# A change to a kernel

A Trainium2 kernel in raw Bass. Each change is traced through the code before it is run; then its result is given, and at the end why.

## The inputs

From the reference program:

~~~python
kernel_name = 'mk_macaron_d4_jaxref_r8_9ecdd6'
~~~

The reference program's inputs, by name, type and shape:

~~~text
L0_attn_x: float32 [4, 512, 128]
L0_attn_wq: float32 [128, 128]
L0_attn_bq: float32 [128]
L0_attn_wu: float32 [128, 128]
L0_attn_bu: float32 [128]
L0_ffn_router_w: float32 [128, 8]
L0_ffn_w0_kernel: float32 [8, 128, 688]
L0_ffn_w1_kernel: float32 [8, 128, 688]
L0_ffn_wo_kernel: float32 [8, 688, 128]
L1_attn_attention_mask: int32 [4, 512]
L1_attn_Wk: float32 [128, 128]
L1_attn_bk: float32 [128]
L1_attn_Wka: float32 [128, 128]
L1_attn_bka: float32 [128]
L1_attn_Wv: float32 [128, 128]
L1_attn_bv: float32 [128]
L1_attn_gamma: float32 [128]
L1_attn_beta: float32 [128]
L1_ffn_w1_w: float32 [512, 128]
L1_ffn_w1_s: float32 [512]
L1_ffn_w2_w: float32 [512, 128]
L1_ffn_w2_s: float32 [512]
L1_ffn_h1_w: float32 [512, 512]
L1_ffn_h1_s: float32 [512]
L1_ffn_h2_w: float32 [512, 512]
L1_ffn_h2_s: float32 [512]
L1_ffn_w3_w: float32 [128, 512]
L1_ffn_w3_s: float32 [128]
L2_attn_Wq: float32 [128, 128]
L2_attn_bq: float32 [128]
L2_attn_Wk: float32 [128, 128]
L2_attn_bk: float32 [128]
L2_attn_Wv: float32 [128, 128]
L2_attn_bv: float32 [128]
L2_attn_Wo: float32 [128, 128]
L2_attn_bo: float32 [128]
L2_ffn_Wr: float32 [128, 8]
L2_ffn_br: float32 [8]
L2_ffn_W_up: float32 [4, 128, 341]
L2_ffn_b_up: float32 [4, 341]
L2_ffn_W_down: float32 [8, 341, 128]
L2_ffn_b_down: float32 [8, 128]
L3_attn_w_q: float32 [128, 128]
L3_attn_w_k: float32 [128, 128]
L3_attn_w_v: float32 [128, 128]
L3_attn_w_o: float32 [128, 128]
L3_ffn_Wr: float32 [128, 8]
L3_ffn_br: float32 [8]
L3_ffn_W1: float32 [8, 128, 512]
L3_ffn_b1: float32 [8, 512]
L3_ffn_W2: float32 [8, 512, 256]
L3_ffn_b2: float32 [8, 256]
L3_ffn_W3: float32 [8, 256, 128]
L3_ffn_b3: float32 [8, 128]
~~~

## The kernel

This version passes the check below. Parts that the changes do not touch are left out, as marked.

~~~python
from contextlib import ExitStack
import numpy as np
import concourse.bass as bass
from concourse import mybir
ALU = mybir.AluOpType
ACT = mybir.ActivationFunctionType
F32 = mybir.dt.float32
BF16 = mybir.dt.bfloat16
F32R = mybir.dt.float32r
I32 = mybir.dt.int32
U32 = mybir.dt.uint32
X = mybir.AxisListType.X
EPS = 1e-5
NT = 16
CHUNKS = 4
# ... lines 16 to 23 left out
    def tick(self, *key):
        self.n += 1
        self.value[key] = self.n
        return self.sem, 1
# ... lines 28 to 31 left out
    def at(self, *key):
        return self.sem, self.value[key] if self.counted else 1
    def now(self):
        return self.sem, self.n
# ... lines 36 to 38 left out
    def wait_ge(self, sem, value):
        if value and self.passed.get(sem.name, 0) < value:
            self.passed[sem.name] = value
            self.e.wait_ge(sem, value)
# ... lines 43 to 46 left out
    def __init__(self, pe, act, dve, pool, sp, banks=None, free=None):
        self.pe, self.act, self.dve, self.pool, self.sp = pe, act, dve, pool, sp
        self.banks, self.free = banks, free
class Pre:
    def __init__(self, sp, buf, pe=None, act=None, dve=None, pool=None, late=None, issue=None, route=None, early=None, halve_act=None, halve_pool=None):
        nothing = lambda q: None
        none = lambda q, c: None
        self.sp, self.buf, self.route = sp, buf, route
        self.early, self.halve_act, self.halve_pool = (f or none for f in (early, halve_act, halve_pool))
        self.pe, self.act, self.dve, self.pool, self.late, self.issue = (f or nothing for f in (pe, act, dve, pool, late, issue))
# ... lines 57 to 62 left out
def build(nc, ins, out):
    ctx = ExitStack()
    with ctx:
        signals = []
        def signal(name):
            signals.append(Signal(ctx.enter_context(nc.semaphore(name))))
            return signals[-1]
        sb = lambda n, s, d=F32: ctx.enter_context(nc.sbuf_tensor(n, s, d))
        wide = [ctx.enter_context(nc.psum_tensor(f"bank{i}", [128, 1024], F32))[:, :] for i in range(4)]
        bank = [wide[i // 2][:, i % 2 * 512:i % 2 * 512 + 512] for i in range(8)]
        x = sb("x", [128, NT, 128])
        def pair(name, shape):
            at = nc.sbuf_base
            return sb(name, shape), nc.alloc_sbuf_tensor_at(name + "r", [128, 2048], F32R, offset=at)[:, :]
        XN, XNr = zip(*[pair(f"xn{i}", [128, NT, 128]) for i in range(2)])
        XT, XTr = zip(*[pair(f"xT{i}", [128, 2048]) for i in range(2)])
        cf = sb("cf", [128, CONST_F.shape[1]])
# ... lines 80 to 86 stand in the diff
            size = -(-n * (2 if dt == BF16 else 4) // 64) * 64
            a = nc.sbuf_base
            for lo, hi in sorted(mem["used"]):
                if a < hi and a + size > lo:
                    a = hi
# ... lines 92 to 99 left out
        def fine(name, n):
            return take(name + "h", n, F32R), take(name + "l", n, F32R)
        def part(pair, *at):
            return [z[at] for z in pair]
        def cF(name):
            a, b = CF_AT[name]
            return cf[:, a:b]
# ... lines 107 to 109 left out
        ident, iota = cF("ident"), cF("iota")
        identb, tri, onesb = cB("ident"), cB("tri"), cB("ones")
        te3 = lambda z: z.rearrange("p (t e) -> p t e", e=8)
        bc8 = lambda z: z.unsqueeze(2).to_broadcast([128, NT, 8])
# ... lines 114 to 116 left out
        x_in = [signal(f"x_in{c}") for c in range(CHUNKS)]
        pre_in = [signal("pre_in0"), signal("pre_in1")]
# ... lines 119 to 125 stand in the diff
        mask_set, rank, slot_set, one_hot, dispatched = (signal(n) for n in ("mask_set", "rank", "slot_set", "one_hot", "dispatched"))
        up_done, gelu_set, down_done, y_done = (signal(n) for n in ("up_done", "gelu_set", "down_done", "y_done"))
        def transpose(e, o, i):
            p = i.shape[0]
# ... lines 130 to 167 stand in the diff
            q.wait_ge(*const_in.at())
            q.wait_ge(*xn_set.at(m, c))
            for j in range(4):
                a = transpose(q.e, p[:, j * 128:(j + 1) * 128], XN[m % 2][:, 4 * c + j, :])
            a.then_inc(*feat.tick(m, c))
        def features_act(q, m, c, stage):
            q.wait_ge(*feat.at(m, c))
            q.e.copy(XT[m % 2][:, c * 512:(c + 1) * 512], bank[stage.banks[c]]).then_inc(*xt_set.tick(m, c))
        def finish_pe(q, m, c, stage, pre):
# ... lines 177 to 208 stand in the diff
                q.e.dma_start(o_dram[:, 4 * c:4 * c + 4, :], x[:, 4 * c:4 * c + 4, :]).then_inc(*out_done.land())
        def begin_pe(q, m, stage, pre):
            e = q.e
            if m == 4:
                return
            if pre.route is not None:
# ... lines 215 to 221 stand in the diff
                    for t in range(4 * c, 4 * c + 4):
                        a = e.matmul(bank[stage.banks["logits"]][:, t * 8:t * 8 + 8], XT[m % 2][:, t * 128:(t + 1) * 128],
                                     pre.route, start=True, stop=True)
            if pre.route is not None:
# ... lines 226 to 244 stand in the diff
            if between is not None:
                between(q)
            q.wait_ge(stage_end.sem, 5 * (m + 1))
        def router_dve(q, n, lg, raw, tmp, mx):
# ... lines 249 to 251 left out
            e.tensor_tensor(tmp, lg, bc8(mx), ALU.subtract).then_inc(*step.tick("shifted", n))
# ... lines 253 to 257 left out
            e.tensor_tensor(raw, tmp, bc8(mx), ALU.mult).then_inc(*step.tick())
            q.wait_ge(*step.now())
        def router_act(q, n, tmp):
            q.wait_ge(*step.at("shifted", n))
            q.e.activation(tmp, tmp, ACT.Exp, bias=0.0, scale=1.0).then_inc(*exp_set.tick(n))
        def argmax_dve(q, v, m, mx, tmp, vm):
# ... lines 264 to 268 left out
            e.tensor_tensor(tmp, tmp, te3(cF("ridx")), ALU.mult).then_inc(*step.tick())
# ... lines 270 to 280 left out
        def pre_l0(m):
# ... lines 282 to 284 left out
            xn = XN[m % 2][:, :, :].rearrange("p t n -> p (t n)")
            hi, lo = XNr[1 - m % 2], XTr[1 - m % 2]
            part = lambda z, c: z[:, c * 512:(c + 1) * 512]
            def halve_act(q, c):
                q.wait_ge(*xn_set.at(m, c))
                q.e.copy(part(hi, c), part(xn, c)).then_inc(*x_hi.tick(m, c))
            def halve_pool(q, c):
                q.wait_ge(*x_hi.at(m, c))
                q.e.tensor_tensor(part(lo, c), part(xn, c), part(hi, c).bitcast(F32), ALU.subtract).then_inc(*x_lo.tick(m, c))
            return Pre(sp, (hi, lo), route=rw, halve_act=halve_act, halve_pool=halve_pool)
        def l0_ffn(n, pre, prepare):
# ... lines 296 to 456 left out
            def act(q):
# ... lines 458 to 478 left out
                def up(i, f):
# ... lines 480 to 483 left out
                    e.activation(qr[(6 * i + f) % 4][0:fn, :], up_bank(i, f)[0][0:fn, :], ACT.Gelu_apprx_tanh, bias=0.0,
                                 scale=1.0).then_inc(*gelu_set.tick(n, i, f))
# ... lines 486 to 529 left out
                def chain(a):
                    a.then_inc(*step.tick())
                    q.wait_ge(*step.now())
# ... lines 533 to 632 left out
            def pool(q):
                e = q.e
                def split_in(i, k):
                    w, low = w_in[i % 3][k]
                    q.wait_ge(*w_hi.at(n, i, k))
                    e.tensor_tensor(low, w, wh[i % 2][k].bitcast(F32), ALU.subtract).then_inc(*w_lo.tick(n, i, k))
                def split_out(i):
                    w, low = w_out[i % 2]
                    q.wait_ge(*w_hi.at(n, i, "out"))
                    e.tensor_tensor(low[:, 0:640], w[:, 0:640], woh[i % 2][:, 0:640].bitcast(F32), ALU.subtract)
                    e.tensor_tensor(low[0:48, 640:], w[0:48, 640:], woh[i % 2][0:48, 640:].bitcast(F32),
                                    ALU.subtract).then_inc(*w_lo.tick(n, i, "out"))
                def high(i, f):
# ... lines 646 to 651 left out
                e.memset(G[:, :, 8:32], 0.0).then_inc(*w_lo.tick(n, "pad"))
                split_in(0, 0)
                split_in(0, 1)
                for i in range(8):
                    high(i, 0)
                    high(i, 1)
                    if i + 1 < 8:
                        split_in(i + 1, 0)
                    high(i, 2)
                    if i + 1 < 8:
                        split_in(i + 1, 1)
                    split_out(i)
# ... lines 664 to 669 stand in the diff
                e = q.e
                def load_in(i):
# ... lines 672 to 675 left out
                    w0, w1 = (ins[f"L0_ffn_w{k}_kernel"][i] for k in range(2))
                    e.dma_start(w_in[i % 3][0][0][:, 0:FH], w0).then_inc(*in_load[i % 2].land(n, i))
                    e.dma_start(w_in[i % 3][0][0][:, FH:FH + 64], w1[:, FH - 64:FH]).then_inc(*in_load[i % 2].land(n, i))
                    e.dma_start(w_in[i % 3][1][0], w1[:, 0:640]).then_inc(*in_load[i % 2].land(n, i))
# ... lines 680 to 707 left out
        def pre_l1(m):
            w3, sc, s3 = take("w3_", 512), take("sc", 16).rearrange("p (a f) -> p a f", a=4), take("s3_", 128)
            size = {"w1": 512, "w2": 512, "h1": 2048, "h2": 2048}
            both = {s: twin(s + "_", size[s]) for s in size}
            raw = {s: both[s][0] for s in size}
            W = {s: (take(s + "h", size[s], F32R), both[s][1]) for s in size}
            v4 = lambda z: z.rearrange("p (k n) -> p k n", k=4)
            def sp(q):
                e = q.e
                for s in ("w1", "w2"):
                    e.dma_start(raw[s], ins[s + "T"]).then_inc(*pre_in[m % 2].land(m))
                for s in ("h1", "h2"):
                    e.dma_start(v4(raw[s]), ins[s + "T"].rearrange("(k p) n -> p k n", p=128)).then_inc(*pre_in[m % 2].land(m))
                for i, s in enumerate(("w1_s", "w2_s", "h1_s", "h2_s")):
# ... lines 722 to 737 stand in the diff
            w3, sc, s3, W = pre.buf
            xx = [fine("xx", 512) for _ in range(2)]
            hr = [fine("h", 2048) for _ in range(3)]
# ... lines 741 to 744 left out
            steps = [("up", 0), ("h1", 0)]
            for c in range(CHUNKS):
                steps += [("up", c + 1)] * (c + 1 < CHUNKS) + [("h2", c)] + [("h1", c + 1)] * (c + 1 < CHUNKS) + [("down", c)]
# ... lines 748 to 751 left out
            quick = [(s, c, f) for s, c in steps if s in ("up", "h1") for f in range(4)]
            q_at, q_before = turns(quick, 3)
            refills = [(s, c) for s, c in steps if s in ("up", "h1")]
            h_at, h_before = turns(refills, 3)
            wcol = lambda s, o: part(W[s], slice(None), slice(o, o + 128))
            hcol = lambda i, k: part(hr[i], slice(None), slice(k * 512, (k + 1) * 512))
            gone = {"a": gelu_set, "b": l1_q, "h1": gelu_set, "h2": gelu_set, "down": step}
            def pe(q):
                e = q.e
                def claim(use):
                    if before[use]:
# ... lines 763 to 769 stand in the diff
                        mm3(e, p, wcol("w1", f * 128), xx[c % 2]).then_inc(*up_done.tick(n, c, f))
# ... lines 771 to 777 stand in the diff
                        for k in range(4):
                            q.wait_ge(*(l1_h.at(n, c, k) if s == "h1" else l1_g.at(n, c, k)))
                            a = mm3(e, p, wcol(s, k * 512 + f * 128), hcol(i, k), start=(k == 0), stop=(k == 3))
                        a.then_inc(*l1_mid.tick(n, s, c, f))
                def down(c):
                    for j in range(4):
                        p = claim(("down", c, j))
                        for k in range(4):
                            q.wait_ge(*gelu_set.at(n, "h2", c, k))
                            a = e.matmul(p[:, 0:128], last[c % 2][:, k, j * 128:(j + 1) * 128], w3[:, k, :], start=(k == 0), stop=(k == 3))
# ... lines 788 to 796 left out
            def act(q):
                e = q.e
                def halve_x(c):
                    if c >= 2:
                        q.wait_ge(*l1_b.at(n, c - 2, 3))
                    e.copy(xx[c % 2][0], xT[:, c * 512:(c + 1) * 512]).then_inc(*x_hi.tick(n, c))
                def claim(s, c, f):
# ... lines 804 to 807 left out
                def refill(s, c):
                    b = h_before[s, c]
                    if b:
                        q.wait_ge(*l1_mid.at(n, "h1" if b[0] == "up" else "h2", b[1], 3))
                    return hr[h_at[s, c]][0]
                def up(c):
                    for f in range(4):
                        t = claim("up", c, f)
                        q.wait_ge(*up_done.at(n, c, f))
                        e.activation(t, bank[place["a", c, f]], ACT.Silu, bias=0.0, scale=sc[:, 0, f:f + 1]).then_inc(*gelu_set.tick(n, "a", c, f))
                        h = refill("up", c)
                        q.wait_ge(*l1_q.at(n, "b", c, f))
                        e.copy(h[:, f * 512:(f + 1) * 512], t).then_inc(*l1_h_hi.tick(n, c, f))
                    if c + 1 < CHUNKS:
                        halve_x(c + 1)
                def h1(c):
# ... lines 824 to 830 left out
                def h2(c):
                    for f in range(4):
# ... lines 833 to 835 left out
                        e.activation(last[c % 2][:, f, :], bank[place["h2", c, f]], ACT.Gelu, bias=0.0,
                                     scale=sc[:, 3, f:f + 1]).then_inc(*gelu_set.tick(n, "h2", c, f))
# ... lines 838 to 847 left out
            def dve(q):
# ... lines 849 to 866 left out
                def h1(c):
# ... lines 868 to 905 left out
        w4_turn, w4_xt, key_mm, key_set = (signal(n) for n in ("w4_turn", "w4_xt", "key_mm", "key_set"))
        kk_set, pool_set, back_turn = signal("kk_set"), signal("pool_set"), signal("back_turn")
        def pre_l1_attn(m):
            wk, wka, wv, cols = take("wk", 128), take("wka", 128), take("wv", 128), take("cols", 5)
            vals, kw, kk = (take(s, 2048) for s in ("vals", "kw", "kk"))
            keys = [take("keys", 512) for _ in range(2)]
            xn, xT = XN[m % 2], XT[m % 2]
# ... lines 913 to 918 left out
            def sp(q):
                for o, s in ((wk, "WkT1"), (wka, "WkaT1"), (wv, "WvT1")):
                    q.e.dma_start(o, ins[s]).then_inc(*pre_in[m % 2].land(m))
                for i, s in enumerate(("gamma", "beta", "bk", "bka", "bv")):
                    q.e.dma_start(cols[:, i:i + 1], ins["L1_attn_" + s].rearrange("(p a) -> p a", a=1)).then_inc(*pre_in[m % 2].land(m))
            def claim(q, use):
                b = before[use]
                if b:
                    q.wait_ge(*{"x": w4_xt, "k": key_set, "v": key_set, "w": key_set, "o": xsum}[b[0]].at(
                        *((m + 1, b[1]) if b[0] == "o" else b)))
# ... lines 929 to 942 stand in the diff
                p = claim(q, ("k", c))
                q.wait_ge(*w4_xt.at("x", c))
                q.e.matmul(p, wk, xT[:, s], start=True, stop=True).then_inc(*key_mm.tick("k", c))
                p = claim(q, ("v", c))
                q.e.matmul(p, wv, xT[:, s], start=True, stop=True).then_inc(*key_mm.tick("v", c))
                p = claim(q, ("w", c))
                q.wait_ge(*key_set.at("k", c))
                q.e.matmul(p, wka, keys[c % 2], start=True, stop=True).then_inc(*key_mm.tick("w", c))
            def project_act(q, c):
                s = slice(c * 512, (c + 1) * 512)
# ... lines 953 to 956 left out
                q.e.activation(keys[c % 2], bank[place["k", c]], ACT.Identity, bias=cols[:, 2:3], scale=1.0).then_inc(*key_set.tick("k", c))
                q.wait_ge(*key_mm.at("v", c))
                q.e.activation(vals[:, s], bank[place["v", c]], ACT.Identity, bias=cols[:, 4:5], scale=1.0).then_inc(*key_set.tick("v", c))
                q.wait_ge(*step.at("bias"))
                q.wait_ge(*key_mm.at("w", c))
                q.e.activation(kw[:, s], bank[place["w", c]], ACT.Exp, bias=cols[:, 3:4], scale=128 ** -0.5).then_inc(*key_set.tick("w", c))
            def project_pool(q, c):
                s = slice(c * 512, (c + 1) * 512)
                q.wait_ge(*key_set.at("w", c))
                q.e.tensor_tensor(kk[:, s], kw[:, s], keys[c % 2], ALU.mult).then_inc(*kk_set.tick(c))
            def pe(q):
                q.wait_ge(*xsum.at(m, 3))
# ... lines 969 to 987 stand in the diff
            def pe(q):
                def add(c):
                    p = claim(q, ("o", c))
# ... lines 991 to 995 left out
                for c in range(CHUNKS):
                    if c + 1 < CHUNKS:
                        turn_pe(q, c + 1)
                        project_pe(q, c + 1)
                    if c > 0:
                        add(c - 1)
                add(CHUNKS - 1)
# ... lines 1003 to 1008 stand in the diff
                finish_act(q, m, CHUNKS - 1, stage, nxt)
            def dve(q):
                e = q.e
                def pool_keys(c):
                    s = slice(c * 512, (c + 1) * 512)
                    q.wait_ge(*key_set.at("w", c))
                    e.tensor_tensor_scan(cum[:, s], ones, kw[:, s], 0.0, ALU.mult, ALU.add).then_inc(*step.tick())
                    q.wait_ge(*step.now())
                    e.reciprocal(cum[:, s], cum[:, s]).then_inc(*step.tick())
                    q.wait_ge(*step.now())
                    q.wait_ge(*kk_set.at(c))
                    e.tensor_tensor(kk[:, s], kk[:, s], cum[:, s], ALU.mult).then_inc(*step.tick())
                    q.wait_ge(*step.now())
                    e.tensor_tensor_scan(cum[:, s], ones, kk[:, s], 0.0, ALU.mult, ALU.add).then_inc(*step.tick())
                    q.wait_ge(*step.now())
                    e.tensor_tensor(pr[:, s], cum[:, s], vals[:, s], ALU.mult).then_inc(*pool_set.tick(c))
                def add(c):
                    xc = x[:, 4 * c:4 * c + 4, :].rearrange("p t n -> p (t n)")
                    q.wait_ge(*back_turn.at(c))
# ... lines 1028 to 1037 stand in the diff
                add(CHUNKS - 1)
            def pool(q):
# ... lines 1040 to 1045 stand in the diff
            def sp(q):
                nxt.sp(q)
                for c in range(CHUNKS):
# ... lines 1049 to 1058 left out
        def pre_l2(m):
            wr, wrb = take("wr", 8), take("wrb", 8)
# ... lines 1061 to 1065 left out
            hi, lo = XNr[1 - m % 2], XTr[1 - m % 2]
            cut = lambda z, c: z[:, c * 512:(c + 1) * 512]
            def sp(q):
# ... lines 1069 to 1074 left out
                e.dma_start(wr, ins["L2_ffn_Wr"]).then_inc(*pre_in[m % 2].land(m))
                e.dma_start(wrb, ins["L2_ffn_br"].partition_broadcast(128)).then_inc(*pre_in[m % 2].land(m))
                e.dma_start(bu[:, :, :], ins["bup"]).then_inc(*pre_in[m % 2].land(m))
            def early(q, k):
                e = q.e
                q.wait_ge(*pre_in[m % 2].at(m))
                if k == 0:
                    e.tensor_copy(wuh, wu).then_inc(*w_lo.tick(m, "up high"))
                    q.wait_ge(*w_lo.now())
                    e.tensor_tensor(wul, wu, wuh.bitcast(F32), ALU.subtract).then_inc(*w_lo.tick(m, "up"))
                else:
                    r, o = slice(0, 128 if k < 3 else 86), slice((k - 1) * 1024, k * 1024)
                    e.tensor_copy(wdh[r, o], wd[r, o]).then_inc(*w_lo.tick(m, "down high", k))
                    q.wait_ge(*w_lo.now())
                    e.tensor_tensor(wdl[r, o], wd[r, o], wdh[r, o].bitcast(F32), ALU.subtract).then_inc(*w_lo.tick(m, "down", k))
            def halve_act(q, c):
                q.wait_ge(*xt_set.at(m, c))
                q.e.copy(cut(hi, c), cut(XT[m % 2], c)).then_inc(*x_hi.tick(m, c))
            def halve_pool(q, c):
                q.wait_ge(*x_hi.at(m, c))
                q.e.tensor_tensor(cut(lo, c), cut(XT[m % 2], c), cut(hi, c).bitcast(F32), ALU.subtract).then_inc(*x_lo.tick(m, c))
            return Pre(sp, (wrb, bu, (wuh, wul), (wdh, wdl), (hi, lo)), route=wr, early=early, halve_act=halve_act, halve_pool=halve_pool)
        def l2_ffn(n, pre, prepare):
            m = n + 1
            SAVED = 11
            wrb, bu, whu, whd, xs = pre.buf
            raw, tmp, gate = (te3(take(s, 128)) for s in ("raw", "tmp", "gate"))
# ... lines 1102 to 1126 left out
            def pe(q):
# ... lines 1128 to 1142 left out
                def up(i, f):
                    g, k = i % 4, up_at[i, f]
                    o, fn = g * FM + L2T[f][0], rows(f)
                    cut = slice(i // 4 * 512, i // 4 * 512 + 512)
# ... lines 1147 to 1179 left out
            def act(q):
                e = q.e
                router_act(q, n, tmp)
                def up(i, f):
                    fn, o = rows(f), slice(f * 512, (f + 1) * 512)
                    z = mid[i % 2][0:fn, o]
                    if i >= 2:
                        q.wait_ge(*l2_m_lo.at(n, i - 2, f))
                    q.wait_ge(*up_done.at(n, i, f))
                    e.activation(z, bank[up_at[i, f] % 3][0:fn, :], ACT.Silu, bias=bu[0:fn, i % 4, f:f + 1]).then_inc(*gelu_set.tick(n, i, f))
                    if i >= 3:
                        q.wait_ge(*down_done.at(n, i - 3, 3))
                    q.wait_ge(*w_lo.at(n, "ones"))
                    q.wait_ge(*gelu_set.now())
                    e.copy(hl[i % 3][0][0:fn, o], z).then_inc(*l2_m_hi.tick(n, i, f))
                def save(i, p):
                    q.wait_ge(*down_done.at(n, i, 2 * p + 1))
                    e.copy(ysb[i][:, p * 512:(p + 1) * 512], y_bank(i, p)).then_inc(*l2_y.tick(n, i, p))
                for s, i, k in order:
                    if s == "up":
                        up(i, k)
                    elif s == "down" and k % 2 == 1 and i < SAVED:
                        save(i, k // 2)
                    elif s == "end" and i == 13:
                        for c in range(3):
                            finish_act(q, m, c, stage, nxt)
                finish_act(q, m, 3, stage, nxt)
            def dve(q):
                e = q.e
                def chain(a):
                    a.then_inc(*step.tick())
                    q.wait_ge(*step.now())
# ... lines 1212 to 1219 left out
                for s, bit in enumerate(bits):
                    now, lo = sel[s % 2], sel[s % 2][:, 3:4]
# ... lines 1222 to 1230 left out
                lo = sel[1][:, 3:4]
# ... lines 1232 to 1301 left out
        def l2_attn(n, pre, prepare):
            m = n + 1
            xT = XT[n % 2]
# ... lines 1305 to 1319 left out
            def pe(q):
                e = q.e
                def claim(use):
# ... lines 1323 to 1364 left out
            def act(q):
                e = q.e
                def project(c):
                    q.wait_ge(*lin_neg.at("q", c))
                    e.activation(tq[:, sl(c)], tq[:, sl(c)], ACT.Exp, bias=0.0).then_inc(*pr_eq.tick(c))
                    q.wait_ge(*lin_neg.at("k", c))
                    e.activation(tk[:, sl(c)], tk[:, sl(c)], ACT.Exp, bias=0.0).then_inc(*pr_ek.tick(c))
                project(0)
                for c in range(CHUNKS):
                    if c + 1 < CHUNKS:
                        project(c + 1)
                    q.wait_ge(*lin_read.at(c))
                    e.copy(o[:, sl(c)], bank[place["read", c]]).then_inc(*lin_o.tick(c))
                    if c > 0:
                        finish_act(q, m, c - 1, stage, nxt)
                finish_act(q, m, CHUNKS - 1, stage, nxt)
# ... lines 1381 to 1419 left out
            def pool(q):
                e = q.e
                def project(c):
# ... lines 1423 to 1426 left out
                    q.wait_ge(*xn_set.at(n, c))
# ... lines 1428 to 1454 left out
        g_load = [signal(f"g_load{i}") for i in range(3)]
        y_land = [signal(f"y_land{i}") for i in range(2)]
# ... lines 1457 to 1471 stand in the diff
            tmp, mask, mh, wi, cmp8 = (te3(take(s, 128)) for s in ("tmp", "mask", "mh", "wi", "cmp"))
            mx, vm, te, slf, here = (take(s, 16) for s in ("mx", "vm", "te", "slf", "here"))
# ... lines 1474 to 1478 left out
            xr = [fine("xx", 256) for _ in range(2)]
            hr = [fine("h", 1024) for _ in range(2)]
            qr = [take("q", 256) for _ in range(3)]
            h2r = [take("h2", 512).rearrange("p (k n) -> p k n", k=2) for _ in range(2)]
# ... lines 1483 to 1498 left out
            def claim(q, use):
# ... lines 1500 to 1503 left out
            def pe(q):
                e = q.e
                q.wait_ge(*mask_set.at(n))
                e.matmul(bank[1][:, 0:128], tri, mb, start=True, stop=True)
                e.matmul(bank[2][:, 0:128], onesb, mb, start=True, stop=True).then_inc(*rank.tick(n))
# ... lines 1509 to 1515 stand in the diff
                            e.matmul(p[:, 0:256], xh[0][:, u], hot[i][:, o], start=(t == 0), stop=False)
                            a = e.matmul(p[:, 0:256], xh[1][:, u], hot[i][:, o], start=False, stop=(t == NT - 1))
# ... lines 1518 to 1522 left out
                def up(i):
                    q.wait_ge(*w_set.at(n, i, 1))
                    q.wait_ge(*x_set.at(n, i, 0))
                    for f in range(4):
                        p = claim(q, ("up", i, f))
                        mm3(e, p[:, 0:256], part(wh[i % 2][0], slice(None), slice(f * 128, (f + 1) * 128)),
                            xr[i % 2]).then_inc(*up_done.tick(n, i, f))
                def down(i):
                    q.wait_ge(*w_set.at(n, i, 2))
# ... lines 1532 to 1554 left out
                    else:
                        last(i)
                for c in range(CHUNKS):
# ... lines 1558 to 1566 stand in the diff
                    q.wait_ge(*dispatched.at(n, i))
                    e.copy(xr[i % 2][0], place["fetch", i, 0][:, 0:256]).then_inc(*x_hi.tick(n, i))
                    q.wait_ge(*ex_load[i % 4].at(n, i))
                    e.copy(wh[i % 2][0][0], wb[i % 4][0]).then_inc(*w_hi.tick(n, i, 1))
                    if i >= 2:
                        q.wait_ge(*down_done.at(n, i - 2, 1))
                    e.copy(wh[i % 2][1][0], wb[i % 4][1].rearrange("p k n -> p (k n)")).then_inc(*w_hi.tick(n, i, 2))
                def up(i):
                    for f in range(4):
                        if 4 * i + f >= 3:
                            q.wait_ge(*l3_h.at(n, *q_before(i, f)))
                        q.wait_ge(*up_done.at(n, i, f))
                        e.activation(qr[(4 * i + f) % 3], place["up", i, f][:, 0:256], ACT.Gelu, bias=wb[i % 4][3][:, f:f + 1],
                                     scale=1.0).then_inc(*gelu_set.tick(n, i, f))
                def down(i):
                    if i >= 2:
                        q.wait_ge(*y_done.at(n, i - 2))
                    for f in range(2):
                        q.wait_ge(*down_done.at(n, i, f))
                        e.activation(h2r[i % 2][:, f, :], place["down", i, f][:, 0:256], ACT.Gelu, bias=wb[i % 4][3][:, 4 + f:5 + f],
                                     scale=1.0).then_inc(*l3_gelu2.tick(n, i, f))
                for s, i in steps:
                    if s == "fetch":
                        fetch(i)
                    elif s == "up":
                        up(i)
                    elif s == "down":
                        down(i)
                for c in range(CHUNKS):
                    finish_act(q, m, c, stage, nxt)
            def dve(q):
                e = q.e
                def chain(a):
                    a.then_inc(*step.tick())
                    q.wait_ge(*step.now())
# ... lines 1602 to 1624 left out
                def fetch(i):
# ... lines 1626 to 1633 left out
                    q.wait_ge(*x_hi.at(n, i))
                    e.tensor_tensor(xr[i % 2][1], place["fetch", i, 0][:, 0:256], xr[i % 2][0].bitcast(F32),
                                    ALU.subtract).then_inc(*x_set.tick(n, i, 0))
                    q.wait_ge(*w_hi.at(n, i, 1))
                    e.tensor_tensor(wh[i % 2][0][1], wb[i % 4][0], wh[i % 2][0][0].bitcast(F32), ALU.subtract).then_inc(*w_set.tick(n, i, 1))
                    q.wait_ge(*w_hi.at(n, i, 2))
                    e.tensor_tensor(wh[i % 2][1][1], wb[i % 4][1].rearrange("p k n -> p (k n)"), wh[i % 2][1][0].bitcast(F32),
                                    ALU.subtract).then_inc(*w_set.tick(n, i, 2))
                def up(i):
                    for f in range(4):
# ... lines 1644 to 1649 left out
                        e.tensor_tensor(hr[i % 2][1][:, s], v, hr[i % 2][0][:, s].bitcast(F32), ALU.subtract).then_inc(*l3_h.tick(n, i, f))
# ... lines 1651 to 1664 left out
                for c in range(CHUNKS):
                    q.wait_ge(*y_back[c].at(n))
                    for t in range(4 * c, 4 * c + 4):
                        a = e.scalar_tensor_tensor(x[:, t, :], yg[:, t, :], 0.5, x[:, t, :], ALU.mult, ALU.add)
                    a.then_inc(*xsum.tick(m, c))
# ... lines 1670 to 1677 stand in the diff
                    e.indirect_dma_start(Gd, bass.IndirectOffsetOnAxis(ap=slot[:, t:t + 1], axis=0), xn[:, t, :],
                                         None).then_inc(*sorted_in.land(n))
# ... lines 1680 to 1690 left out
            def sp(q):
                e = q.e
                def load_w(i):
                    u, v, w, bc, b3 = wb[i % 4]
                    if i >= 4:
                        q.wait_ge(*l3_y.at(n, i - 4, 0))
                        q.wait_ge(*w_set.at(n, i - 4, 2))
# ... lines 1698 to 1700 left out
                    done = ex_load[i % 4]
                    e.dma_start(u, one("L3_ffn_W1").rearrange("a p n -> (a p) n")).then_inc(*done.land(n, i))
                    e.dma_start(v, one("L3_ffn_W2").rearrange("a (k p) n -> (a p) k n", p=128)).then_inc(*done.land(n, i))
                    e.dma_start(w, one("L3_ffn_W3").rearrange("a (k p) n -> (a p) k n", p=128)).then_inc(*done.land(n, i))
                    e.dma_start(bc, one("b12c").rearrange("a p n -> (a p) n")).then_inc(*done.land(n, i))
                    e.dma_start(b3, one("L3_ffn_b3").to_broadcast([128, 128])).then_inc(*done.land(n, i))
# ... lines 1707 to 1760 left out
        def pre_attention(kind, m):
# ... lines 1762 to 1770 left out
            qq, src = take("qq", 8192, BF16), take("ks", 8192, BF16)
# ... lines 1772 to 1781 left out
            def act(q):
                q.wait_ge(*qk_mm.at(m, 0))
                q.e.activation(full, bank[7], ACT.Identity, bias=bcol, scale=1.0).then_inc(*qk_full.tick(m, 0))
                q.wait_ge(*qk_rem.at(m, 0))
                q.e.copy(parts[1], rem).then_inc(*qk_second.tick(m, 0))
                q.wait_ge(*qk_rest.at(m, 0))
                q.e.copy(parts[2], rem).then_inc(*qk_third.tick(m, 0))
            def dve(q):
                e = q.e
                q.wait_ge(*qk_full.at(m, 0))
                e.tensor_copy(parts[0], full).then_inc(*qk_first.tick(m, 0))
                q.wait_ge(*qk_first.now())
                e.tensor_tensor(rem, full, parts[0], ALU.subtract).then_inc(*qk_rem.tick(m, 0))
                q.wait_ge(*qk_second.at(m, 0))
                e.tensor_tensor(rem, rem, parts[1], ALU.subtract).then_inc(*qk_rest.tick(m, 0))
# ... lines 1797 to 1806 left out
        def attention(kind, n, pre, prepare):
            m = n + 1
            xT = XT[n % 2]
            wq, wk, wv, wo, bcol, bub, ebuf, qq0, src = pre.buf
            scale = 128 ** -0.5 if kind == 0 else 8 ** -0.5
# ... lines 1812 to 1919 left out
            def pe(q):
# ... lines 1921 to 1934 left out
                def stage_a(t, u):
                    qq, kk = pieces[(t // 4) % 2]
# ... lines 1937 to 1954 left out
                def values(t):
                    kk = pieces[(t // 4) % 2][1]
# ... lines 1957 to 1963 left out
                def stage_b(t, u):
                    qq, kk = pieces[(t // 4) % 2]
# ... lines 1966 to 2042 left out
            def act(q):
# ... lines 2044 to 2071 left out
                def stage_b(t, u):
# ... lines 2073 to 2077 left out
                    for j in range(2):
                        q.wait_ge(*at_b.at(n, t, u, j))
                        e.activation(er[u][:, j * 512:(j + 1) * 512], b_bank(t, u, j), ACT.Exp, bias=0.0,
                                     scale=scale).then_inc(*at_e.tick(n, t, u, j))
# ... lines 2082 to 2199 left out
            def pool(q):
                e = q.e
                def close(t):
                    dst = osb[:, t, :].rearrange("p (c d) -> p c d", d=8) if kind == 0 else osb[:, :, t * 8:t * 8 + 8]
# ... lines 2204 to 2243 left out
            def sp(q):
# ... lines 2245 to 2265 left out
                def constant_rows(i):
                    qq, kk = pieces[i]
# ... lines 2268 to 2326 left out
        nxt = first_pre = prepare(0)
# ... lines 2328 to 2353 left out
        def dve_program(q):
            q.wait_ge(*constb_in.at())
# ... lines 2356 to 2367 stand in the diff
            for c in range(CHUNKS):
                finish_pool(q, 0, c, first_pre)
# ... lines 2370 to 2437 left out
        at, o = {}, 0
# ... lines 2439 to 2461 left out
def kernel(**inputs):
# ... lines 2463 to 2466 left out
    for n, src in _TRANSPOSED.items():
# ... lines 2468 to 2478 left out
    ins = {n: nc.dram_tensor(f"in_{n}", a.shape, mybir.dt.from_np(a.dtype), kind="ExternalInput").ap()
           for n, a in arrays.items()}
    ins["scratch"] = nc.dram_tensor("scratch", (2, 16, 24, 2048), BF16, kind="Internal").ap()
    ins["sorted_x"] = nc.dram_tensor("sorted_x", (3840, 128), F32, kind="Internal").ap()
    ins["sorted_y"] = nc.dram_tensor("sorted_y", (3840, 128), F32, kind="Internal").ap()
# ... lines 2484 to 2487 left out
~~~

## The check

Each version is built for the chip and then run in the instruction-level simulator with its race detector on. The run must end, and the outputs must be finite and agree with the reference within bounds. A version can fail by a data race, a semaphore race, a deadlock, NaN or inf, wrong values, a read of memory that it has not written, or a refusal by the build. The simulator fills memory that was never written with NaN and refuses most reads of bytes that still belong to an earlier tile.

## Change 1, to the kernel above

~~~diff
--- before.py
+++ after.py
@@ -80,7 +80,7 @@
         cb = sb("cb", [128, CONST_B.shape[1]], BF16)
         st = sb("st", [128, NT, 6])
         mv = sb("mv", [128, NT, 2])
-        rs = sb("rs", [128, NT])
+        rs, nb, sq = (sb(k, [128, NT]) for k in ("rs", "nb", "sq"))
         lg_sb = sb("lg", [128, 128])
         mem = {"n": 0, "used": [], "tensors": {}}
         def take(name, n, dt=F32):
@@ -119,7 +119,6 @@
         step, steppool = signal("dve_step"), signal("pool_step")
         stage_end = signal("stage_end")
         xsum, var, rstd, xn_set = (signal(n) for n in ("xsum", "var", "rstd", "xn_set"))
-        var2, rstd2, xn2_set = (signal(n) for n in ("var2", "rstd2", "xn2_set"))
         feat, xt_set, route_mm, logits = (signal(n) for n in ("feat", "xt_set", "route_mm", "logits"))
         exp_set = signal("exp_set")
         w_hi, w_set, w_lo, x_hi, x_set, x_lo = (signal(n) for n in ("w_hi", "w_set", "w_lo", "x_hi", "x_set", "x_lo"))
@@ -130,38 +129,41 @@
             return e.transpose(o, i, ident[0:p, 0:p] if i.dtype == F32 else identb[0:p, 0:p])
         def tile_key(m, t):
             return (m, t // 4) if t % 4 == 3 else (m, t // 4, t % 4)
-        def stats_dve(q, m, c, src, done):
-            e = q.e
+        def stats_dve(q, m, c):
+            e, k = q.e, slice(4 * c, 4 * c + 4)
             for t in range(4 * c, 4 * c + 4):
-                a = e.bn_stats(st[:, t, :], src[:, t, :])
+                a = e.bn_stats(st[:, t, :], x[:, t, :])
             a.then_inc(*step.tick())
             q.wait_ge(*step.now())
             for t in range(4 * c, 4 * c + 4):
                 a = e.bn_aggr(mv[:, t, :], st[:, t, :])
-            a.then_inc(*done.tick(m, c))
-        def stats_pool(q, m, c, ready, done):
-            e, r = q.e, rs[:, 4 * c:4 * c + 4]
-            q.wait_ge(*ready.at(m, c))
-            e.tensor_scalar(r, mv[:, 4 * c:4 * c + 4, 1], EPS, None, ALU.add).then_inc(*steppool.tick())
-            q.wait_ge(*steppool.now())
+            a.then_inc(*var.tick(m, c))
+            q.wait_ge(*var.now())
+            e.tensor_scalar(nb[:, k], mv[:, k, 0], -1.0, None, ALU.mult).then_inc(*step.tick("mean", m, c))
+        def stats_pool(q, m, c):
+            e, k = q.e, slice(4 * c, 4 * c + 4)
+            def chain(a):
+                a.then_inc(*steppool.tick())
+                q.wait_ge(*steppool.now())
             q.wait_ge(*const_in.at())
-            e.tensor_tensor(r, r, cF("mhalf")[:, 4 * c:4 * c + 4], ALU.pow).then_inc(*done.tick(m, c))
-        def apply_dve(q, m, c, src, dst, ready, done):
-            q.wait_ge(*ready.at(m, c))
+            q.wait_ge(*var.at(m, c))
+            chain(e.tensor_scalar(rs[:, k], mv[:, k, 1], EPS, None, ALU.add))
+            chain(e.tensor_tensor(rs[:, k], rs[:, k], cF("mhalf")[:, k], ALU.pow))
+            if m == 4:
+                chain(e.tensor_tensor(sq[:, k], mv[:, k, 1], rs[:, k], ALU.mult))
+                chain(e.tensor_tensor(sq[:, k], sq[:, k], rs[:, k], ALU.mult))
+                chain(e.tensor_scalar(sq[:, k], sq[:, k], EPS, None, ALU.add))
+                chain(e.tensor_tensor(sq[:, k], sq[:, k], cF("mhalf")[:, k], ALU.pow))
+                chain(e.tensor_tensor(rs[:, k], rs[:, k], sq[:, k], ALU.mult))
+            q.wait_ge(*step.at("mean", m, c))
+            e.tensor_tensor(nb[:, k], nb[:, k], rs[:, k], ALU.mult).then_inc(*rstd.tick(m, c))
+        def apply_act(q, m, c):
+            q.wait_ge(*rstd.at(m, c))
             for t in range(4 * c, 4 * c + 4):
-                a = q.e.tensor_scalar(dst[:, t, :], src[:, t, :], mv[:, t, 0:1], rs[:, t:t + 1], ALU.subtract, ALU.mult)
-            a.then_inc(*done.tick(m, c))
-        def norm_dve(q, m, c):
-            apply_dve(q, m, c, x, XN[m % 2], rstd, xn_set)
-            if m == 4:
-                n = XN[m % 2]
-                if c > 0:
-                    apply_dve(q, m, c - 1, n, n, rstd2, xn2_set)
-                q.wait_ge(*xn_set.at(m, c))
-                stats_dve(q, m, c, n, var2)
-        def norm_pool(q, m, c):
-            if m == 4:
-                stats_pool(q, m, c, var2, rstd2)
+                a = q.e.activation(XN[m % 2][:, t, :], x[:, t, :], ACT.Identity, bias=nb[:, t:t + 1], scale=rs[:, t:t + 1])
+            a.then_inc(*xn_set.tick(m, c))
+        def lag(m):
+            return 2 if m == 2 else 1
         def features_pe(q, m, c, stage):
             p = bank[stage.banks[c]]
             stage.free(q, c)
@@ -177,32 +179,30 @@
             if m < LAST:
                 if c == 3:
                     pre.pe(q)
-                if m != 4 and c >= 2:
-                    features_pe(q, m, c - 2, stage)
+                if m != 4 and c >= lag(m):
+                    features_pe(q, m, c - lag(m), stage)
         def finish_act(q, m, c, stage, pre):
             if m < LAST:
-                if c == 3:
+                if c == 3 and m != 4:
                     pre.act(q)
-                if m != 4 and c >= 2:
-                    features_act(q, m, c - 2, stage)
-                    pre.halve_act(q, c - 2)
+                if m != 4 and c >= lag(m):
+                    features_act(q, m, c - lag(m), stage)
+                apply_act(q, m, c)
+                if m != 4 and c >= lag(m):
+                    pre.halve_act(q, c - lag(m))
         def finish_dve(q, m, c, pre, ready=None):
             if m < LAST:
                 if c == 3:
                     pre.dve(q)
-                if c > 0:
-                    norm_dve(q, m, c - 1)
                 q.wait_ge(*(ready or xsum.at(m, c)))
-                stats_dve(q, m, c, x, var)
+                stats_dve(q, m, c)
         def finish_pool(q, m, c, pre):
             if m < LAST:
+                stats_pool(q, m, c)
                 if c == 3:
                     pre.pool(q)
-                if c > 0:
-                    norm_pool(q, m, c - 1)
-                stats_pool(q, m, c, var, rstd)
-                if c >= 2:
-                    pre.halve_pool(q, c - 2)
+                if c >= lag(m):
+                    pre.halve_pool(q, c - lag(m))
         def finish_sp(q, m, c):
             if m == LAST:
                 q.wait_ge(*xsum.at(m, c))
@@ -215,7 +215,7 @@
                 stage.free(q, "logits")
                 q.wait_ge(*pre_in[m % 2].at(m))
             for c in range(CHUNKS):
-                if c >= 2:
+                if c > 3 - lag(m):
                     features_pe(q, m, c, stage)
                 if pre.route is not None:
                     q.wait_ge(*xt_set.at(m, c))
@@ -226,19 +226,18 @@
                 a.then_inc(*route_mm.tick(m))
         def begin_act(q, m, stage, pre):
             if m == 4:
+                pre.act(q)
                 return
-            for c in (2, 3):
+            for c in range(4 - lag(m), CHUNKS):
                 features_act(q, m, c, stage)
-            pre.halve_act(q, 2)
+                if c < 3:
+                    pre.halve_act(q, c)
             if pre.route is not None:
                 q.wait_ge(*route_mm.at(m))
                 q.e.copy(lg_sb[:, :], bank[stage.banks["logits"]][:, 0:128]).then_inc(*logits.tick(m))
             pre.halve_act(q, 3)
-        def begin_dve(q, m):
-            norm_dve(q, m, 3)
         def begin_pool(q, m, pre):
-            norm_pool(q, m, 3)
-            for c in (2, 3):
+            for c in range(4 - lag(m), CHUNKS):
                 pre.halve_pool(q, c)
         def barrier(q, m, between=None):
             q.e.drain().then_inc(*stage_end.tick(m))
@@ -664,6 +663,8 @@
                     high(i, 3)
                     high(i, 4)
                     high(i, 5)
+                for k in range(4):
+                    nxt.early(q, k)
                 for c in range(CHUNKS):
                     finish_pool(q, m, c, nxt)
             def sp(q):
@@ -722,16 +723,13 @@
                     e.dma_start(sc[:, i, :], ins[s]).then_inc(*pre_in[m % 2].land(m))
                 e.dma_start(v4(w3), ins["w3T"].rearrange("(k p) n -> p k n", p=128)).then_inc(*pre_in[m % 2].land(m))
                 e.dma_start(s3, ins["L1_ffn_w3_s"].partition_broadcast(128)).then_inc(*pre_in[m % 2].land(m))
-            def act(q):
+            def early(q, k):
+                s = ("w1", "w2", "h1", "h2")[k]
                 q.wait_ge(*pre_in[m % 2].at(m))
-                for s in raw:
-                    q.e.copy(W[s][0], raw[s]).then_inc(*w_hi.tick(m, s))
-            def dve(q):
-                q.wait_ge(*pre_in[m % 2].at(m))
-                for s in raw:
-                    q.wait_ge(*w_hi.at(m, s))
-                    q.e.tensor_tensor(W[s][1], raw[s], W[s][0].bitcast(F32), ALU.subtract).then_inc(*w_set.tick(m, s))
-            return Pre(sp, (v4(w3), sc, s3, W), act=act, dve=dve)
+                q.e.tensor_copy(W[s][0], raw[s]).then_inc(*w_lo.tick(m, s, "high"))
+                q.wait_ge(*w_lo.now())
+                q.e.tensor_tensor(W[s][1], raw[s], W[s][0].bitcast(F32), ALU.subtract).then_inc(*w_lo.tick(m, s))
+            return Pre(sp, (v4(w3), sc, s3, W), early=early)
         def l1_ffn(n, pre, prepare):
             m = n + 1
             xT = XT[n % 2]
@@ -763,7 +761,7 @@
                         q.wait_ge(*gone[before[use][0]].at(n, *before[use]))
                     return bank[place[use]]
                 def up(c):
-                    q.wait_ge(*w_set.at(n, "w2"))
+                    q.wait_ge(*w_lo.at(n, "w2"))
                     q.wait_ge(*x_set.at(n, c))
                     for f in range(4):
                         p = claim(("a", c, f))
@@ -771,7 +769,7 @@
                         p = claim(("b", c, f))
                         mm3(e, p, wcol("w2", f * 128), xx[c % 2]).then_inc(*l1_b.tick(n, c, f))
                 def middle(s, c):
-                    q.wait_ge(*w_set.at(n, s))
+                    q.wait_ge(*w_lo.at(n, s))
                     i = h_at["up" if s == "h1" else "h1", c]
                     for f in range(4):
                         p = claim((s, c, f))
@@ -929,14 +927,15 @@
                 return bank[place[use]]
             def turn_pe(q, c):
                 p = claim(q, ("x", c))
-                q.wait_ge(*xn2_set.at(m, c))
+                q.wait_ge(*xn_set.at(m, c))
                 for j in range(4):
                     a = transpose(q.e, p[:, j * 128:(j + 1) * 128], xn[:, 4 * c + j, :])
                 a.then_inc(*w4_turn.tick(c))
-            def turn_dve(q, c):
+            def turn_act(q, c):
+                q.wait_ge(*pre_in[m % 2].at(m))
                 q.wait_ge(*w4_turn.at(c))
-                q.e.tensor_scalar(xT[:, c * 512:(c + 1) * 512], bank[place["x", c]], cols[:, 0:1], cols[:, 1:2], ALU.mult,
-                                  ALU.add).then_inc(*w4_xt.tick("x", c))
+                q.e.activation(xT[:, c * 512:(c + 1) * 512], bank[place["x", c]], ACT.Identity, bias=cols[:, 1:2],
+                               scale=cols[:, 0:1]).then_inc(*w4_xt.tick("x", c))
             def project_pe(q, c):
                 s = slice(c * 512, (c + 1) * 512)
                 q.wait_ge(*pre_in[m % 2].at(m))
@@ -969,19 +968,18 @@
                 turn_pe(q, 0)
                 project_pe(q, 0)
             def act(q):
+                turn_act(q, 0)
                 project_act(q, 0)
             def dve(q):
                 q.wait_ge(*pre_in[m % 2].at(m))
                 q.e.tensor_scalar(cols[:, 3:4], cols[:, 3:4], 128 ** -0.5, None, ALU.mult).then_inc(*step.tick("bias"))
-                turn_dve(q, 0)
             def pool(q):
                 project_pool(q, 0)
-            return Pre(sp, (cols, vals, kw, kk, place, claim, turn_pe, turn_dve, project_pe, project_act, project_pool),
+            return Pre(sp, (cols, vals, kw, kk, place, claim, turn_pe, turn_act, project_pe, project_act, project_pool),
                        pe=pe, act=act, dve=dve, pool=pool)
         def l1_attn(n, pre, prepare):
             m = n + 1
-            xn = XN[n % 2]
-            cols, vals, kw, kk, place, claim, turn_pe, turn_dve, project_pe, project_act, project_pool = pre.buf
+            cols, vals, kw, kk, place, claim, turn_pe, turn_act, project_pe, project_act, project_pool = pre.buf
             cum, pr = take("cum", 2048), take("pr", 2048)
             nxt = prepare(m)
             ones = cF("onesrow")
@@ -1003,6 +1001,7 @@
             def act(q):
                 for c in range(CHUNKS):
                     if c + 1 < CHUNKS:
+                        turn_act(q, c + 1)
                         project_act(q, c + 1)
                     if c > 0:
                         finish_act(q, m, c - 1, stage, nxt)
@@ -1028,10 +1027,6 @@
                     e.tensor_tensor(xc, xc, bank[place["o", c]], ALU.add).then_inc(*xsum.tick(m, c))
                     finish_dve(q, m, c, nxt)
                 for c in range(CHUNKS):
-                    if c + 1 < CHUNKS:
-                        turn_dve(q, c + 1)
-                    if c == 0:
-                        apply_dve(q, n, CHUNKS - 1, xn, xn, rstd2, xn2_set)
                     pool_keys(c)
                     if c > 0:
                         add(c - 1)
@@ -1040,6 +1035,8 @@
                 for c in range(CHUNKS):
                     if c + 1 < CHUNKS:
                         project_pool(q, c + 1)
+                    for k in ((0, 1) if c == 1 else (2, 3) if c == 3 else ()):
+                        nxt.early(q, k)
                     if c > 0:
                         finish_pool(q, m, c - 1, nxt)
                 finish_pool(q, m, CHUNKS - 1, nxt)
@@ -1457,15 +1454,23 @@
         y_back = [signal(f"y_back{i}") for i in range(CHUNKS)]
         def pre_l3(m):
             wr, wrb = take("wr", 8), take("wrb", 8)
+            xn = XN[m % 2][:, :, :].rearrange("p t n -> p (t n)")
+            hi, lo = XNr[1 - m % 2], XTr[1 - m % 2]
+            cut = lambda z, c: z[:, c * 512:(c + 1) * 512]
             def sp(q):
                 q.e.dma_start(wr, ins["L3_ffn_Wr"]).then_inc(*pre_in[m % 2].land(m))
                 q.e.dma_start(wrb, ins["L3_ffn_br"].partition_broadcast(128)).then_inc(*pre_in[m % 2].land(m))
-            return Pre(sp, wrb, route=wr)
+            def halve_act(q, c):
+                q.wait_ge(*xn_set.at(m, c))
+                q.e.copy(cut(hi, c), cut(xn, c)).then_inc(*x_hi.tick(m, "in", c))
+            def halve_pool(q, c):
+                q.wait_ge(*x_hi.at(m, "in", c))
+                q.e.tensor_tensor(cut(lo, c), cut(xn, c), cut(hi, c).bitcast(F32), ALU.subtract).then_inc(*x_lo.tick(m, "in", c))
+            return Pre(sp, (wrb, (hi, lo)), route=wr, halve_act=halve_act, halve_pool=halve_pool)
         def l3_ffn(n, pre, prepare):
             m = n + 1
             NTL, EARLY = 15, 2
-            xn, wrb = XN[n % 2], pre.buf
-            xh = fine("xh", 2048)
+            xn, (wrb, xh) = XN[n % 2], pre.buf
             wb = [(take("w1", 512), take("w2", 1024).rearrange("p (k n) -> p k n", k=4),
                    take("w3", 256).rearrange("p (k n) -> p k n", k=2), take("bc", 6), take("b3", 128)) for _ in range(4)]
             wh = [(fine("w1", 512), fine("w2", 1024)) for _ in range(2)]
@@ -1509,7 +1514,7 @@
                 def fetch(i):
                     p = claim(q, ("fetch", i, 0))
                     if i < EARLY:
-                        q.wait_ge(*x_lo.at(n))
+                        q.wait_ge(*x_lo.at(n, "in", 3))
                         for t in range(NT):
                             o, u = slice(t * 256, (t + 1) * 256), slice(t * 128, (t + 1) * 128)
                             q.wait_ge(*one_hot.at(n, i, t))
@@ -1558,9 +1563,6 @@
                     finish_pe(q, m, c, stage, nxt)
             def act(q):
                 e = q.e
-                for c in range(CHUNKS):
-                    q.wait_ge(*xn_set.at(n, c))
-                e.copy(xh[0], xn[:, :, :].rearrange("p t n -> p (t n)")).then_inc(*x_hi.tick(n))
                 def fetch(i):
                     if i >= 2:
                         q.wait_ge(*up_done.at(n, i - 2, 3))
@@ -1670,8 +1672,6 @@
                     finish_dve(q, m, c, nxt)
             def pool(q):
                 e = q.e
-                q.wait_ge(*x_hi.at(n))
-                e.tensor_tensor(xh[1], xn[:, :, :].rearrange("p t n -> p (t n)"), xh[0].bitcast(F32), ALU.subtract).then_inc(*x_lo.tick(n))
                 q.wait_ge(*zero_in.at())
                 q.wait_ge(*slot_set.at(n))
                 for t in range(NT):
@@ -2356,12 +2356,10 @@
             q.e.tensor_copy(cb[:, :], cb0).then_inc(*step.tick("consts"))
             for c in range(CHUNKS):
                 finish_dve(q, 0, c, first_pre, ready=x_in[c].at())
-            begin_dve(q, 0)
             barrier(q, 0)
             for n, (s, nxt) in enumerate(stages):
                 s.dve(q)
                 if n + 1 < LAST:
-                    begin_dve(q, n + 1)
                     barrier(q, n + 1)
         def pool_program(q):
             q.e.memset(zeros, 0.0).then_inc(*zero_set.tick())
~~~

### Trace

1. Hunks in order.
- Allocation: `nb`, `sq` added, [128,16] fp32 each; `var2`, `rstd2`, `xn2_set` removed.
- Norm: `stats_dve` also writes `nb` = −mean; `stats_pool` forms `rs` and `nb*rs`, with a closed-form second norm for m=4; `apply_act` writes `XN[m%2]` on ScalarE; `lag(m)` is 2 for m=2, else 1.
- `finish_*`, `begin_*`: lag applied; `pre.act` for m=4 moves into `begin_act`; `pre.pool` now follows `stats_pool`; `begin_dve` goes.
- `l0_ffn` and `l1_attn` pool: `nxt.early` calls added.
- `pre_l1`: the weight split moves to GpSimd on `w_lo`; PE waits follow.
- `l1_attn`: `turn_dve` becomes `turn_act`; `turn_pe` waits on `xn_set`.
- `pre_l3`, `l3_ffn`: `xh` becomes `XNr/XTr[1-m%2]`, filled per chunk; `fetch` waits on `x_lo(n,"in",3)`.

2. Norm chain. `bn_aggr` ticks `var`, `q.wait_ge(*var.now())` precedes the `nb` write, and GpSimd waits on `var.at(m, c)` and `step.at("mean", m, c)`. Every Pool read-after-write goes through `chain`. `apply_act` waits on `rstd.at(m, c)`, ticked by the last Pool op, so `rs` and `nb` are complete. The next stage rewrites them only after `barrier`, where each engine drains. All new operands are fp32 SBUF; `turn_act` reads PSUM from ScalarE, which has that port. Growth is 128 bytes per partition, and `xh` (two 8 KiB takes) is freed.

3. Values for m=4. After the first norm the mean is 0 and the variance is var·rs². `sq` = (var·rs·rs + EPS)^−0.5, `rs` = rs·sq, `nb` = −mean·rs. That equals two norms in sequence.

4. Schedule with lag 1. Act: c=0 apply(0); c=1 features(0), apply(1), halve(0); c=2 features(1), apply(2), halve(1); c=3 `pre.act`, features(2), apply(3), halve(2); `begin_act` runs `range(3, 4)`: features(3), then halve(3). PE: `c > 2` gives features(3). Pool: `range(3, 4)`. Each chunk occurs once. With lag 2 the ranges are the old (2, 3). A cycle? PE features(c−1) needs apply(c−1), issued one call earlier on Act. At c=3 `pre.act` needs `pre.pe` and `pre.dve`, both issued first in their c=3 calls; the attention `pre.pe` body is left out.

5. m=4 start. `pre.pe` waits on `xsum(4,3)` and `xn_set(4,0)`, which apply(0) gives. Act does apply(3) and then, in `begin_act`, `turn_act(0)` and `project_act(0)`. `pre.pool` waits on `key_set("w",0)`, which comes after apply(3); that needs `rstd(4,3)`, and `stats_pool` now precedes `pre.pool`, so the cycle is broken. The `cols` DMA is covered by the added `pre_in` wait in `turn_act`. In `l1_attn`, PE turn(c+1) needs `xn_set(4,c+1)`, all issued in the prior stage; `claim` still waits on `w4_xt`.

6. Waits lost with the removed blocks. `x_hi.at(n)` and `x_lo.at(n)` are replaced by per-chunk keys. The Pool scatter of `xn` formerly followed `x_hi.at(n)`; now `halve_pool(3)` waits on `x_hi(m,"in",3)`, which follows `xn_set(m,3)`, a counter of ScalarE only. `x_lo(n,"in",3)` is ticked last by one engine, so chunks 0 to 2 are covered. `w_lo.at(n,"w2")` comes after "w1" on the same counter.

7. The write into `XN[m%2]` moved from VectorE to ScalarE. Are earlier readers of those bytes finished? apply(c) follows `xsum(m,c)`, or the `ready` given in its place, through `var` and `rstd`, as `apply_dve` did. In stage n, `XN[m%2]` aliases `XNr[1-n%2]`, the `hi` half read by PE in the ffn stages. For `l0_ffn` and `l3_ffn` the finish calls come after the expert loops. In `l2_ffn` `hi` holds feature-major chunks that `up` reads with `cut = i // 4 * 512`, i up to 15, while `finish_act` for c=0..2 runs at ("end", 13) and writes columns 0..1535. Experts 12 to 15 read columns 1536..2047; chunk c is read by i=4c..4c+3, which `xsum(m,c)`, or the `ready` given in its place, presumably follows; those lines are left out. Chunk 3 is applied at the end.

8. `XT[m%2]` in `l2_ffn` aliases `lo`. features(c−1) writes chunk c−1 after `xn_set(m,c-1)`; the same dependency closes it.

9. New halving in `pre_l3`. It runs inside stage n = m−1, `l2_attn`, and writes `hi = XNr[1-m%2]` = `XN[n%2]` and `lo = XTr[1-m%2]` = `XT[n%2]`. `l2_attn` reads the second: `xT = XT[n % 2]`, and Pool `project(c)` waits on `xn_set.at(n, c)`. halve(c−1) is issued in `finish_act(m, c)`, called at loop index c+1, after `lin_read.at(c+1)`; it waits on `xn_set(m,c-1)`. Chunk c−1 readers belong to `project(c-1)`, upstream of `xsum(m,c-1)` by data flow. Whether the residual add reads `XN[n%2]` is left out; such a read would also precede `xsum`.

10. Existing halvings now run one chunk earlier. `pre_l2` runs in `l1_attn` (n=4, m=5): `hi` = `XN[0]`, read by `turn_pe(c)`; `lo` = `XT[0]`, written by `turn_act(c)` and read by `project_pe(c)`. halve(c−1) follows `xt_set(5,c-1)`, hence `xsum(5,c-1)`, `back_turn`, `pool_set`, `key_set("v")`: readers of chunk c−1 are done. `pre_l0` (m=1) follows `xn_set(1,c-1)` only; `XT[0]` chunk c−1 may serve the attention stage's projections per piece, and those lines are left out. Lag 2 is kept for m=2 alone.

11. Bank use by features. `stage.free(q, c)` guards PE's write into `bank[stage.banks[c]]`; the `banks` and `free` definitions are left out, and features for chunk 2 now runs at c=3 inside the stage, before `begin_pe`. In `l1_attn`, PE add(3) calls features(2) after its own "o" claim, and the guard cannot be tested from the printed lines.

12. `early` calls. `pre_l1.early` waits on `pre_in[m%2].at(m)` and on `w_lo.now()` between copy and subtract; `W[s][1]` is the twin of `raw[s]`, an elementwise in-place write. In `l0_ffn` Pool calls it after the expert loop; `nxt.sp` issue position is left out. In `l1_attn` `nxt.sp(q)` is first on SP, so `pre_in[1]` arrives. `pre_l2.early` is unchanged by the diff and already printed in the passing version, so a caller may already exist in left-out lines; the diff context for the `l1_attn` Pool block shows only `project_pool` and `finish_pool`, and no other caller is printed. If `l2_ffn` also calls `early`, the second call rewrites halves after `w_lo.at(n,"up")` could be met or re-ticks keys; that line is left out and the verdict does not rest on it. Among printed lines each k runs once: (0,1) at c=1, (2,3) at c=3. `wu`, `wd` placement is left out as well.

13. Weighing. No printed line yields a certain fault. Chains on `var`, `step`, `rstd`, `xn_set` are complete, the m=4 cycle is opened by the Pool reorder, and the folded norm is algebraically exact. The riskiest new access is the `pre_l3` halving into `XN[n%2]` and `XT[n%2]` during `l2_attn`, closed by `q.wait_ge(*xn_set.at(m, c))`, which follows `xsum(m,c)`. Remaining doubt lies in the unprinted `free` guards, `early` callers and ScalarE rounding of x·rs + nb ahead of routing; a data race would be the likeliest failure. The forecast is a pass.

Verdict before the run: it passes the check (chance of passing: 57 in 100).

### Result

The version passed the check. It also gave the right result on a Trainium2 chip.

## Why change 1 passed

A near version deadlocked:

~~~text
DeadlockException: Deadlock detected!
simulate(): machine quiescent with 29 timeline(s) still parked — deadlock:
  core 0 I-17315: parked on SemWait { wait: SyncWait { sync_type: semaphore, id: 158, ant_name: Some("w4_xt"), wait_mode: sem_ge_imm, wait_value: Some(1), wait_reg: None }, receive_overhead_ns: 29 }
  core 0 I-2651: parked on SemWait { wait: SyncWait { sync_type: semaphore, id: 160, ant_name: Some("key_set"), wait_mode: sem_ge_imm, wait_value: Some(3), wait_reg: None }, receive_overhead_ns: 35 }
[cut]
~~~

From that version to this one:

~~~diff
--- before.py
+++ after.py
@@ -199,7 +199,7 @@
         def finish_pool(q, m, c, pre):
             if m < LAST:
+                stats_pool(q, m, c)
                 if c == 3:
                     pre.pool(q)
-                stats_pool(q, m, c)
                 if c >= lag(m):
                     pre.halve_pool(q, c - lag(m))
~~~

The fragile place is the start of stage m=4, where the change moved the write of `XN[m % 2]` to ScalarE and `pre.act` into `begin_act`. ScalarE now runs `apply_act(q, m, 3)` before `turn_act(q, 0)` and `project_act(q, 0)`. `apply_act` waits on `rstd.at(m, c)`, ticked by the last GpSimd instruction of `stats_pool`. `pre.pool` is `project_pool(q, 0)`, which waits on `key_set.at("w", 0)`.

The order in `finish_pool` decides it: `stats_pool(q, m, c)` stands before `if c == 3: pre.pool(q)`. In the near version it stood after, so GpSimd waited for `key_set`, ScalarE waited for `rstd` of chunk 3, and the `key_set` tick lay behind that wait on ScalarE's queue.

The message fits. `project_act(0)` ticks `key_set` for "k", "v", "w", so "w" is 3: I-2651, parked on `key_set` at 3, is likely GpSimd's wait. I-17315, parked on `w4_xt` at 1, is likely PE's `w4_xt.at("x", 0)` in `project_pe`, met only by `turn_act(0)`. The `rstd` wait is not in the printed part.

The rule: a wait holds everything behind it on its queue, so a producer must precede any wait that depends on its consumer. The cycle comes from the code; the Trainium skill, "PSUM — Partial Sum Buffer", gives the ScalarE and GpSimd queues as strict FIFO. Such a cycle would likely hang a chip (not run).

The trace in hindsight. Step 5 decided it: it traced `pre.pool` to `key_set("w",0)`, apply(3) and `rstd(4,3)`, and named the reorder in `finish_pool` as what opens the cycle. Steps 9, 10, 12 and 13 very likely place stages wrongly. The stage list is left out, but `l1_attn` at m=4 fits only the order ffn, attention, ffn in each layer, and `pre_l2.early` had no caller in the old `l1_attn` Pool block. On that order `l1_attn` is followed by `pre_l1` (m=5), not `pre_l2` (steps 10 and 12); `pre_l0` has m=0 and m=2, not m=1, and the lag of 2 is kept at m=2 alone (step 10); and the `pre_l3` halving runs inside `l2_ffn` and `attention`, not `l2_attn` (steps 9 and 13). Step 7 calls i=12 to 15 experts, but `i % 4` picks the weights and `i // 4` the chunk. Step 13 ranked the `pre_l3` halving as riskiest; the near run shows a failure at the order of step 5 instead. Steps 4, 7, 9, 10, 11 and 12 rested on left-out lines, step 7 on a guess ("presumably follows") and step 8 on that same guess. The pass settles those doubts for this check: no race found at the `free` guards, the aliased halves or the `early` calls. The chip run settles the ScalarE rounding doubt for these inputs.

To carry over. When a change moves a step onto another engine's queue in raw Bass, list each queue's waits in program order at the stage boundary and check that no engine waits on a tick that sits behind a wait for that engine's own later output.
